# A change to a kernel

A Trainium2 kernel in raw Bass. Each change is traced through the code before it is run; then its result is given, and at the end why.

## The inputs

From the reference program:

~~~python
kernel_name = 'mk_adaln_ffn_d4_seqx_r8_2e5187'
~~~

The reference program's inputs, by name, type and shape:

~~~text
x: float32 [64, 32, 512]
cond_128: float32 [64, 128]
fside_S_0: float32 [32]
L0_cond_weight: float32 [32, 8, 9]
L0_cond_c_weight: float32 [32, 128]
L0_ffn_base_W: float32 [512, 512]
L0_ffn_gate_W: float32 [28, 512]
L0_ffn_lora_A: float32 [28, 8, 512]
L0_ffn_lora_B: float32 [28, 512, 8]
L1_cond_W0: float32 [128, 128]
L1_cond_b0: float32 [128]
L1_cond_W1: float32 [128, 128]
L1_cond_b1: float32 [128]
L1_cond_W2: float32 [128, 8]
L1_cond_b2: float32 [8]
L1_cond_weight: float32 [8, 32, 32, 1]
L1_cond_bias_k: float32 [8, 32]
L1_ffn_w: float32 [512, 512]
L1_ffn_b: float32 [512]
L2_cond_W0: float32 [128, 128]
L2_cond_b0: float32 [128]
L2_cond_W1: float32 [128, 128]
L2_cond_b1: float32 [128]
L2_cond_W2: float32 [128, 8]
L2_cond_b2: float32 [8]
L2_cond_weight: float32 [8, 32, 32, 1]
L2_cond_bias_k: float32 [8, 32]
L2_ffn_W_gate: float16 [1792, 512]
L2_ffn_W_up: float16 [1792, 512]
L2_ffn_W_down: float16 [512, 1792]
L3_cond_W0: float32 [128, 128]
L3_cond_b0: float32 [128]
L3_cond_W1: float32 [128, 128]
L3_cond_b1: float32 [128]
L3_cond_W2: float32 [128, 8]
L3_cond_b2: float32 [8]
L3_cond_weight: float32 [8, 32, 32, 1]
L3_cond_bias_k: float32 [8, 32]
L3_ffn_gate_w: float32 [513, 3]
L3_ffn_gate_b: float32 [3]
L3_ffn_w1: float32 [3, 512, 512]
L3_ffn_b1: float32 [3, 512]
L3_ffn_w2: float32 [3, 512, 512]
L3_ffn_b2: float32 [3, 512]
~~~

## The kernel

This version passes the check below. Parts that the changes do not touch are left out, as marked.

~~~python
from contextlib import ExitStack
import concourse.bass as bass
from concourse import mybir
F32 = mybir.dt.float32
F32R = mybir.dt.float32r
I32 = mybir.dt.int32
BF16 = mybir.dt.bfloat16
U32 = mybir.dt.uint32
ALU = mybir.AluOpType
ACT = mybir.ActivationFunctionType
AX = mybir.AxisListType
P = 128
BATCH, CH, D = 64, 32, 512
BPT = P // CH
TILES = BATCH // BPT
GT = 4
GROUPS = TILES // GT
GTOK = GT * P
KT = D // P
# ... lines 20 to 30 left out
COND_LAYERS = 3
# ... lines 32 to 36 left out
MT = M2 // P
# ... lines 38 to 42 left out
SLOTS, SINGLE, EARLY = BATCH // BPT, 14, 10
LAST = GROUPS - 1
# ... lines 45 to 48 left out
PASSES = [(t, k) for t in range(SINGLE) for k in "AB"] + [(t, k) for t in range(SINGLE, SLOTS) for k in "012"]
FIRST_PASS = [2 * t if t <= SINGLE else 2 * SINGLE + 3 * (t - SINGLE) for t in range(SLOTS + 1)]
class Chain:
    def __init__(self, eng, sem):
        self.eng, self.sem, self.base, self.k = eng, sem, 0, 0
    def begin(self, base):
        self.base, self.k = base, 0
    def link(self, ins):
        self.k += 1
        ins.then_inc(self.sem, 1)
        self.eng.wait_ge(self.sem, self.base + self.k)
def parts(a, b):
    (ah, al), (bh, bl) = a, b
    return ((ah, bh), (ah, bl), (al, bh))
def flags(code):
    return code % 2, code // 2
def build(nc, x_rows, x_taps, cond_t, fside, cw_t, conv_w, l0_w, l0_ga, l0_lb,
          mlp_w01, mlp_w2, mlp_b01, mlp_b2, mix_w, l1_w, l1_b,
          wg, wu, wd, gate_w, gate_w_last, gate_b, w1, b1, w2, b2, out):
    with ExitStack() as ctx:
        def sb(name, shape, dt, stack=ctx):
            return stack.enter_context(nc.sbuf_tensor(name, shape, dt))
        def sem(name):
            return ctx.enter_context(nc.semaphore(name))
        xd = nc.dram_tensor("xd", [TILES, P, D], F32, kind="Internal").ap()
        xd2 = nc.dram_tensor("xd2", [TILES * P, D], F32, kind="Internal").ap()
# ... lines 75 to 81 stand in the diff
            b1b = sb("b1b", [P, D], F32, st)
            biasb = sb("biasb", [P, BATCH], F32, st)
# ... lines 84 to 90 left out
        bdh = sb("bdh", [P, GT, P], F32R)
        bdl = sb("bdl", [P, GT, P], F32R)
        mask4 = sb("mask4", [P, BPT], F32)
        ident = sb("ident", [P, P], F32)
# ... lines 95 to 101 left out
        with ExitStack() as st:
# ... lines 103 to 128 left out
            wsc = sb("wsc", [P, 3, KT], F32, st)
# ... lines 130 to 178 left out
        xch = sb("xch", [P, 2, D], F32R)
        xcl = sb("xcl", [P, 2, D], F32R)
        tf = sb("tf", [P, KT, GTOK], F32)
# ... lines 182 to 187 left out
        th = sb("th", [P, KT, GTOK], F32R)
        tl = sb("tl", [P, KT, GTOK], F32R)
# ... lines 190 to 222 left out
        bank = [ctx.enter_context(nc.psum_tensor(f"bank{i}", [P, 512], F32)) for i in range(8)]
# ... lines 224 to 226 left out
        p_acc, p_pre = bank[4:8], bank[0:4]
# ... lines 228 to 234 stand in the diff
            sem(f"s_{n}") for n in "m1 g1 at att atc agc".split())
        s_sw, s_wqf, s_wqr, s_wqt, s_wqc = (sem(f"s_{n}") for n in "sw wqf wqr wqt wqc".split())
        ch_set = sem("ch_set")
        d_tap, d_xin, d_st1 = ([sem(f"d_{n}{i}") for i in range(2)] for n in "tap xin st1_".split())
        (s_taph, s_tapl, s_cv, s_cvs, s_tt, s_t0h, s_t0l, s_ga, s_gd, s_ge, s_hm, s_ht, s_hth, s_htl, s_base, s_y0,
         s_x1, s_x1h, s_x1l, s_x1b, s_bdf, s_bdh, s_bdl, s_cd1, s_c1, s_qb, s_qt, s_qtc, s_y1, s_yt, s_x2) = (
            sem(f"s1_{n}") for n in ("taph tapl cv cvs tt t0h t0l ga gd ge hm ht hth htl base y0 "
                                     "x1 x1h x1l x1b bdf bdh bdl cd1 c1 qb qt qtc y1 yt x2").split())
        ch_gate, ch_q = sem("ch_gate"), sem("ch_q")
        d_xc = [sem(f"d_xc{i}") for i in range(2)]
        d_bias, d_xres, d_st = sem("d_bias"), sem("d_xres"), sem("d_st")
        s_xch, s_xclp, s_xcld, s_gf, s_gh, s_gl, s_cond, s_tf, s_th, s_tld, s_tlp, s_res, s_tr2, s_te2 = (
            sem(f"s2_{n}") for n in "xch xclp xcld gf gh gl cond tf th tld tlp res tr2 te2".split())
        d_w2, d_raw = sem("d_w2"), sem("d_raw")
        d_late = [sem(f"d_late{i}") for i in range(2)]
        s_w3, s_w4 = sem("s_w3"), sem("s_w4")
        s_gate, s_up, s_sil, s_hf, s_hh, s_hl, s_down = (sem(f"s2_{n}") for n in "gate up sil hf hh hl down".split())
        d_b1, d_b2, d_tsd, d_gsd = (sem(f"d3_{n}") for n in "b1 b2 tsd gsd".split())
# ... lines 253 to 263 left out
        def _(sp):
# ... lines 265 to 287 left out
            sp.dma_start(b1b[:], l1_b.partition_broadcast(P)).then_inc(d_b1b, 16)
# ... lines 289 to 291 left out
            sp.dma_start(gwb[:], gate_w_last.partition_broadcast(P)).then_inc(d_l3, 16)
            sp.dma_start(gbb[:], gate_b.partition_broadcast(P)).then_inc(d_l3, 16)
            def store_agg(l):
                sp.wait_ge(s_agc, 3 * (l + 1))
                sp.dma_start(aggd[l * BATCH:(l + 1) * BATCH, :], aggs[:, l]).then_inc(d_agg, 16)
            def tables(l):
                sp.wait_ge(d_agg, 16 * (l + 1))
                mixed = aggd[l * BATCH:(l + 1) * BATCH, :].rearrange("(t b) n -> b t n", b=BPT)
                for b in range(BPT):
                    rows = slice(CH * b, CH * (b + 1))
                    dst = ag1[rows] if l == 0 else ag23[rows, (l - 1) * TILES:l * TILES]
                    sp.dma_start(dst, mixed[b, :, 0:AGW].rearrange("t (i o) -> i t o", i=CH)).then_inc(d_tab, 16)
                for b in range(BPT):
                    rows = slice(CH * b, CH * (b + 1))
                    sp.dma_start(bcol23[rows, (l - 1) * TILES:l * TILES] if l else bcol1[rows],
                                 mixed[b, :, AGW:AGB].rearrange("t o -> o t"),
                                 allow_slow_non_contiguous=True).then_inc(d_tab if l else d_cond, 16)
# ... lines 309 to 311 left out
            store_agg(1)
# ... lines 313 to 320 stand in the diff
                sp.dma_start(bias23[:].rearrange("p (b o) -> p b o", o=CH),
                             aggd[BATCH:GT * BPT + BATCH, AGW:AGB].partition_broadcast(P)).then_inc(d_bias, 16)
            for n in range(TILES):
                if n >= 2 and n + 3 < TILES:
# ... lines 325 to 333 stand in the diff
                    tables(n - 1)
# ... lines 335 to 341 left out
            sp.wait_ge(s_xclp, 2)
# ... lines 343 to 365 left out
            def store_rows(c):
# ... lines 367 to 369 left out
                sp.dma_start(gsd[c * GTOK:(c + 1) * GTOK].rearrange("(a p) n -> p a n", p=P), gt8[:],
                             allow_slow_non_contiguous=True).then_inc(d_gsd, 16)
# ... lines 372 to 401 left out
        def _(pool):
# ... lines 403 to 448 left out
            def x1_bias(t):
                if t == 0:
                    pool.wait_ge(d_b1b, 16)
# ... lines 452 to 454 left out
                nc.gpsimd.tensor_tensor(x1b[:, t % 2], x1[:], b1b[:], ALU.add).then_inc(s_x1b, 1)
# ... lines 456 to 463 left out
            def diag_rest(n):
                pool.wait_ge(s_gh, n + 1)
                nc.gpsimd.tensor_tensor(bdl[:], bdf[:], bdh[:].bitcast(F32), ALU.subtract).then_inc(s_gl, 1)
            def x_lo(c, j):
# ... lines 468 to 476 stand in the diff
                for dst, src in matrices:
                    pool.dma_start(dst[:, cols], src[:, cols]).then_inc(d_w2, 16)
            def step(t):
# ... lines 480 to 485 left out
                if t == 8:
                    pool.wait_ge(d_tab, 16 * 5 * BPT)
# ... lines 488 to 496 stand in the diff
                    pool.wait_ge(s_w0l, KT)
                    pool.wait_ge(s_gas, 2)
# ... lines 499 to 504 stand in the diff
                nc.gpsimd.tensor_scalar(dst, src, 1.0, 1.0, ALU.mult, ALU.mult).then_inc(done, 1)
            pool.wait_ge(d_ga, 16)
            rounded(gah[:], ga_raw[:], s_gas)
            pool.wait_ge(d_mix, 16)
            rounded(mixh[:, 0], mixr[:, 0], s_mix)
            tap_lo(1)
            pool.wait_ge(d_w0, 16)
            rounded(w0h[:, 2], w0_raw[:, 2], s_w0p)
            rounded(w0h[:, 3], w0_raw[:, 3], s_w0p)
            pool.wait_ge(s_mix, 2)
            pool.wait_ge(s_hm, 1)
# ... lines 516 to 518 left out
            pool.wait_ge(s_sw, 1)
            for k in range(KT):
                nc.gpsimd.tensor_scalar(w1_raw[:, k], w1_raw[:, k], wsc[:, 2, k:k + 1], MAGIC, ALU.mult, ALU.add).then_inc(s_wqf, 1)
# ... lines 522 to 527 left out
            for t in range(2, TILES):
# ... lines 529 to 536 stand in the diff
                at = W1_AT + e * 8 * D
                for half in range(2):
                    done = 8 * e + 4 * half
                    if done:
                        pool.wait_ge(s_w3, done)
                    pool.dma_start(raw3[:], w1[:, e, 2 * half:2 * half + 2]).then_inc(d_raw, 16)
                    pool.wait_ge(d_raw, 16 * (2 * e + half + 1))
                    for k in range(2):
                        hi = slice(at + (2 * half + k) * D, at + (2 * half + k + 1) * D)
                        nc.gpsimd.tensor_scalar(wda[:, hi], raw3[:, k], 1.0, 1.0, ALU.mult, ALU.mult).then_inc(s_w3, 1)
                    for k in range(2):
                        hi = slice(at + (2 * half + k) * D, at + (2 * half + k + 1) * D)
                        lo = slice(hi.start + KT * D, hi.stop + KT * D)
                        pool.wait_ge(s_w3, done + k + 1)
                        nc.gpsimd.tensor_tensor(wda[:, lo], raw3[:, k], wda[:, hi].bitcast(F32), ALU.subtract).then_inc(s_w3, 1)
            LATE_W = ([("w2", n) for n in range(6)] + [x for k in range(KT) for x in (("w2", 6 + k), ("w1", k))]
                      + [("w2", 10), ("w2", 11)])
            def late_load(n):
                kind, k = LATE_W[n]
                src = w2[:, k // FT, k % FT] if kind == "w2" else w1[:, 2, k]
                pool.dma_start(raw3[:, n % 2], src).then_inc(d_late[n % 2], 16)
            def late_split(n):
                kind, k = LATE_W[n]
                if kind == "w2":
                    pool.wait_ge(s_up, LAST * MT + k + 1)
                    hi, lo = wgr[:, k * D:(k + 1) * D], wur[:, k * D:(k + 1) * D]
                else:
                    pool.wait_ge(s_down, LAST * MT + KT + k + 1)
                    hi, lo = wda[:, k * D:(k + 1) * D], wda[:, (KT + k) * D:(KT + k + 1) * D]
                pool.wait_ge(d_late[n % 2], 16 * (n // 2 + 1))
                nc.gpsimd.tensor_scalar(hi, raw3[:, n % 2], 1.0, 1.0, ALU.mult, ALU.mult).then_inc(s_w4, 1)
                pool.wait_ge(s_w4, 2 * n + 1)
                nc.gpsimd.tensor_tensor(lo, raw3[:, n % 2], hi.bitcast(F32), ALU.subtract).then_inc(s_w4, 1)
                if n + 2 < len(LATE_W):
                    pool.wait_ge(s_w4, 2 * n + 2)
                    late_load(n + 2)
            def constants():
# ... lines 574 to 587 left out
                def blocks(m, op, base, step, channel):
# ... lines 589 to 616 left out
            for s in range(1, LAST):
                pool.wait_ge(s_cond, (s + 1) * GT)
# ... lines 619 to 624 left out
            pool.wait_ge(s_cond, GROUPS * GT)
# ... lines 626 to 628 left out
            late_load(0)
# ... lines 630 to 636 stand in the diff
                    diag_full(TILES + LAST * GT)
# ... lines 638 to 642 left out
            def gather_t(t):
                pool.wait_ge(s_idx, 1 if t < EARLY else 2)
                pool.wait_ge(d_tsd, 16 * (LAST if t < EARLY else GROUPS))
                if t == 2:
                    pool.wait_ge(s_gl, 2 * GROUPS)
# ... lines 648 to 650 left out
            def gather_g(t):
                pool.wait_ge(d_gsd, 16 * (LAST if t < EARLY else GROUPS))
                if t >= 4:
                    pool.wait_ge(s_hw, FIRST_PASS[t - 3])
                nc.gpsimd.indirect_dma_start(xgg[:, t % 4], None, table(gsd, t), row(t)).then_inc(d_gg[t % 4], 16)
            def gather_b(t):
                pool.wait_ge(d_st, 16 * (LAST if t < EARLY else GROUPS))
# ... lines 658 to 668 left out
            def scatter(t):
                pool.wait_ge(s_out, t + 1)
# ... lines 671 to 679 stand in the diff
            gather_t(2)
# ... lines 681 to 684 left out
            for t in range(SLOTS - 1):
                scatter(t)
                if t + 2 < SLOTS:
# ... lines 688 to 697 left out
        def _(act):
# ... lines 699 to 761 left out
            def integers_t(t):
                act.wait_ge(s_qt, t + 1)
                if t >= 1:
                    act.wait_ge(s_y1, t)
                nc.scalar.activation(qt[:].rearrange("p a n -> p (a n)"), p_qt[:].bitcast(BF16)[:, 0:D],
                                     ACT.Copy).then_inc(s_qtc, 1)
# ... lines 768 to 779 left out
            def x_hi(c, j, k, wait_cond=True):
                act.wait_ge(d_xc[j % 2], k)
                if wait_cond:
                    act.wait_ge(s_cond, c * GT + j - 1)
                nc.scalar.activation(xch[:, j % 2], xc[:, j % 2], ACT.Copy).then_inc(s_xch, 1)
            def diag_hi(n):
                act.wait_ge(s_gf, n + 1)
                nc.scalar.activation(bdh[:], bdf[:], ACT.Copy).then_inc(s_gh, 1)
            def t_hi():
                for kt in range(KT):
                    act.wait_ge(s_tf, kt + 1)
# ... lines 791 to 803 stand in the diff
                    act.wait_ge(s_lg, (c - 1) * GT)
                nc.scalar.activation(tf[:, j], bank[3][:], ACT.Identity,
                                     bias=bcol23[:, c * GT + j:c * GT + j + 1]).then_inc(s_te2, 1)
            def step(t):
# ... lines 808 to 813 left out
                    tap_hi(t + 2)
# ... lines 815 to 820 stand in the diff
                hidden_hi(t)
# ... lines 822 to 835 left out
            nc.scalar.activation(identb[:], ident[:], ACT.Copy).then_inc(s_atc, 1)
# ... lines 837 to 840 left out
            nc.scalar.activation(lbh[:], lb_raw[:], ACT.Copy).then_inc(s_lbs, 1)
# ... lines 842 to 855 left out
            for t in range(2, TILES):
# ... lines 857 to 865 stand in the diff
                act.wait_ge(s_res, (c + 1) * GT)
                if j < 2:
                    act.wait_ge(s_cond, (c + 2) * GT)
                else:
                    act.wait_ge(s_c3, c * GT + j - 1)
                nc.scalar.activation(xch[:, j % 2], xres[:, j], ACT.Copy).then_inc(s_x3h, 1)
            def x3_last_hi(k):
                act.wait_ge(s_res, LAST * GT + k + 1)
                if k >= 1:
                    act.wait_ge(s_c3, LAST * GT + k)
                nc.scalar.activation(xlh[:], xres[:, GT - 1 - k], ACT.Copy).then_inc(s_x3h, 1)
            def rows_out(c, k):
                act.wait_ge(s_c3, c * GT + k + 1)
# ... lines 879 to 885 stand in the diff
                nc.scalar.activation(tf[:, j], bank[2 if c == LAST else 3][:], ACT.Identity,
                                     bias=bcol23[:, TILES + c * GT + j:TILES + c * GT + j + 1]).then_inc(s_te, 1)
# ... lines 888 to 942 left out
            def functions(p):
                kind = PASSES[p][1]
                act.wait_ge(s_s1, p + 1)
                if p >= 2:
                    act.wait_ge(s_hw, p - 1)
                if kind != "1":
                    nc.scalar.activation(f1[:, p % 2], s1[:, p % 2], ACT.Tanh, scale=1.0 if kind in "A0" else 0.5).then_inc(s_f1, 1)
                if kind in "AB1":
                    nc.scalar.activation(f2[:, p % 2], s1[:, p % 2], ACT.Gelu).then_inc(s_f2, 1)
            def bias_products(t):
                if t == 0:
                    act.wait_ge(d_b2, 16)
                    act.wait_ge(s_gf, 2 * GROUPS)
# ... lines 956 to 966 left out
                for dst, src, g in zip(prods, rows_, gates):
                    nc.scalar.activation(dst, src, ACT.Copy, scale=xgg[:, t % 4, g:g + 1]).then_inc(s_prod, 1)
# ... lines 969 to 992 stand in the diff
            rows = [act.value_load(idx[CH * q:CH * q + 1, SLOTS - 1:SLOTS], min_val=0, max_val=(BATCH - 1) * CH) for q in (2, 3)]
            act.wait_ge(d_out[0], 16 * SLOTS // 2)
            act.wait_ge(d_out[1], 16 * (SLOTS // 2 - 1))
            act.wait_ge(s_out, SLOTS)
            for q, at in zip((2, 3), rows):
                act.dma_start(out.rearrange("t p d -> (t p) d")[bass.ds(at, CH), :],
                              ob[CH * q:CH * (q + 1), (SLOTS - 1) % 2]).then_inc(d_end, 16)
            act.wait_ge(d_end, 16 * BPT)
        @block.vector
        def _(dve):
# ... lines 1003 to 1060 left out
            def absmax(t):
                dve.wait_ge(s_c1, t + 1)
                v.tensor_reduce(sx[:, 0:1], c1[:], AX.X, ALU.max, apply_absolute_value=True).then_inc(ch_q, 1)
            def scale(t):
                quant_done(t, 1)
                v.tensor_scalar(sx[:, 1:2], sx[:, 0:1], 1.0 / QMAX, QEPS, ALU.mult, ALU.max).then_inc(ch_q, 1)
            def inverse(t):
                quant_done(t, 2)
                v.reciprocal(sx[:, 2:3], sx[:, 1:2]).then_inc(ch_q, 1)
            def rounded(t):
                quant_done(t, 3)
                v.tensor_scalar(c1[:], c1[:], sx[:, 2:3], MAGIC, ALU.mult, ALU.add).then_inc(ch_q, 1)
            def integers(t):
                quant_done(t, 4)
                if t >= 1:
                    dve.wait_ge(s_qt, t)
# ... lines 1077 to 1083 stand in the diff
            def hidden_lo(t):
                dve.wait_ge(s_hth, t + 1)
                v.tensor_tensor(hts[:, 1].rearrange("p b n -> p (b n)"), p_ht,
                                hts[:, 0].rearrange("p b n -> p (b n)").bitcast(F32), ALU.subtract).then_inc(s_htl, 1)
            def gating(t, q):
                dve.wait_ge(s_ga, t + 1)
                v.tensor_copy(lg[:], p_ga[:, ER:ER + E0]).then_inc(ch_gate, 1)
                if q is not None:
                    scale(q)
# ... lines 1093 to 1097 left out
                v.tensor_tensor(gs[:, 3:4], mx8[:, 1:2], mx8[:, 0:1], ALU.subtract).then_inc(s_gd, 1)
# ... lines 1099 to 1156 left out
            v.tensor_tensor(lbl[:], lb_raw[:], lbh[:].bitcast(F32), ALU.subtract).then_inc(s_lbs, 1)
# ... lines 1158 to 1163 left out
            def quantised(t):
                absmax(t)
                scale(t)
                inverse(t)
                rounded(t)
                integers(t)
            def x_lo(c, tiles=(2, 3)):
                for j in tiles:
# ... lines 1172 to 1200 stand in the diff
            route = Chain(dve, ch_rt)
            blend = Chain(dve, ch_b)
# ... lines 1203 to 1208 left out
            def logits(c, k, experts=range(E3)):
# ... lines 1210 to 1217 left out
                if E3 - 1 in experts:
                    v.tensor_reduce(rt[:, ABS + j:ABS + j + 1], tf[:, j], AX.X, ALU.add, apply_absolute_value=True).then_inc(s_lg, 1)
            def shares(c):
# ... lines 1221 to 1226 left out
                for e in range(E3):
                    ins = v.tensor_scalar(col(RB + GT * e), col(TMP + 16), gwb[:, e:e + 1], gbb[:, e:e + 1], ALU.mult, ALU.add)
# ... lines 1229 to 1235 stand in the diff
                v.tensor_tensor(col(TMP + 28), col(TMP + 20), c_, ALU.max)
                route.link(v.tensor_tensor(col(TMP + 32), col(TMP + 20), c_, ALU.min))
                v.tensor_tensor(col(TMP + 36), col(TMP + 24), col(TMP + 32), ALU.max)
                route.link(v.tensor_tensor(col(TMP + 40), col(TMP + 24), c_, ALU.min))
# ... lines 1240 to 1245 stand in the diff
                v.tensor_tensor(ab, a0, b0, ALU.is_ge)
                v.tensor_tensor(ac, a0, c0, ALU.is_ge)
                route.link(v.tensor_tensor(bc, b0, c0, ALU.is_ge))
                route.link(v.tensor_scalar(col(NG, 12), col(G, 12), -1.0, 1.0, ALU.mult, ALU.add))
                for n, (x, y) in enumerate(((ab, ac), (nab, bc), (nac, nbc))):
                    v.tensor_tensor(col(I1 + GT * n), x, y, ALU.mult)
                for n, (x, y) in enumerate(((nab, nac), (ab, nbc), (ac, bc))):
                    ins = v.tensor_tensor(col(MISS + GT * n), x, y, ALU.mult)
                route.link(ins)
                route.link(v.tensor_tensor(col(NG, 12), col(I1, 12), col(MISS, 12), ALU.add))
                v.tensor_scalar(col(I2, 12), col(NG, 12), -1.0, 1.0, ALU.mult, ALU.add).then_inc(s_miss, 1)
            def route_two(c):
                dve.wait_ge(s_ee, c + 1)
                dve.wait_ge(s_miss, c + 1)
                route.link(v.tensor_scalar(col(TMP + 20), col(EE), 1.0, None, ALU.add))
                route.link(v.tensor_tensor(col(TMP + 24), col(TMP + 20), col(EE + 4), ALU.add))
                route.link(v.scalar_tensor_tensor(col(TMP + 28), col(TMP + 24), 1e-8, col(TMP + 20), ALU.mult, ALU.add))
                route.link(v.reciprocal(col(TMP + 32), col(TMP + 28)))
                route.link(v.tensor_tensor(col(TMP + 36), col(EE), col(TMP + 32), ALU.mult))
                v.tensor_tensor(three(G), three(I1), col(TMP + 32).unsqueeze(1).to_broadcast([P, E3, GT]), ALU.mult)
                route.link(v.tensor_tensor(three(NG), three(I2), col(TMP + 36).unsqueeze(1).to_broadcast([P, E3, GT]), ALU.mult))
                route.link(v.tensor_tensor(col(GA, 12), col(G, 12), col(NG, 12), ALU.add))
                if c >= 1:
                    dve.wait_ge(d_gsd, 16 * c)
                g = [col(GA + GT * e) for e in range(E3)]
                v.tensor_tensor(col(TMP + 44), g[1], col(MISS), ALU.mult)
                route.link(v.tensor_tensor(col(TMP + 48), g[1], col(MISS + 2 * GT), ALU.mult))
                v.tensor_copy(gt8[:, :, A0], g[0])
                v.tensor_copy(gt8[:, :, A1], col(TMP + 44))
                v.tensor_copy(gt8[:, :, B1], col(TMP + 48))
                v.tensor_scalar(gt8[:, :, B2], g[2], 0.5, None, ALU.mult)
                v.tensor_copy(gt8[:, :, G1], g[1])
                v.tensor_copy(gt8[:, :, G2], g[2])
                v.tensor_tensor(gt8[:, :, GF], g[0], col(TMP + 44), ALU.add)
                v.tensor_tensor(gt8[:, :, GS], g[2], col(TMP + 48), ALU.add).then_inc(s_gates, 1)
# ... lines 1281 to 1340 left out
            for s in range(GROUPS):
                c = s - 1
                for m in range(MT):
# ... lines 1344 to 1347 left out
                    v.tensor_tensor(hf[:, m % 2], p_pre[(2 * m + 1) % 3][:], sil[:, m % 2], ALU.mult).then_inc(s_hf, 1)
                    dve.wait_ge(s_hh, s * MT + m + 1)
                    v.tensor_tensor(hl[:, m % HSLOTS], hf[:, m % 2], hh[:, m % HSLOTS].bitcast(F32), ALU.subtract).then_inc(s_hl, 1)
                    if s >= 1 and 3 <= m < 7:
# ... lines 1352 to 1357 stand in the diff
                    if s >= 1 and m == 9:
# ... lines 1359 to 1363 left out
                    if s < LAST and MT - GT < m < MT - 1:
                        x_lo(s + 1, (m - (MT - GT) + 1,))
# ... lines 1366 to 1368 left out
            def tokens_lo(t):
                dve.wait_ge(s_xth, t + 1)
                v.tensor_tensor(xcl[:, t % 2], bank[3][:], xch[:, t % 2].bitcast(F32), ALU.subtract).then_inc(s_xtl, 1)
            def x3_lo(k):
                dve.wait_ge(s_x3h, LAST * GT + k + 1)
                v.tensor_tensor(xll[:], xres[:, GT - 1 - k], xlh[:].bitcast(F32), ALU.subtract).then_inc(s_x3l, 1)
            def b1_add(p, v1, v2):
                kind = PASSES[p][1]
# ... lines 1377 to 1385 left out
            def activated(p):
                t, kind = PASSES[p]
                a, b, h, x = f1[:, p % 2], f2[:, p % 2], hw[:, p % 2], s1[:, p % 2]
                def gate(n):
                    return xgg[:, t % 4, n:n + 1]
                tanhs = sum(k != "1" for _, k in PASSES[:p + 1])
                gelus = sum(k in "AB1" for _, k in PASSES[:p + 1])
                if p == FIRST_PASS[t]:
                    dve.wait_ge(d_gg[t % 4], 16 * (t // 4 + 1))
                if kind != "1":
                    dve.wait_ge(s_f1, tanhs)
                if p >= 2:
                    dve.wait_ge(s_tr, p - 1)
                if kind == "A":
                    blend.link(v.tensor_scalar(a, a, gate(A0), None, ALU.mult))
                    dve.wait_ge(s_f2, gelus)
                    v.scalar_tensor_tensor(h, b, gate(A1), a, ALU.mult, ALU.add).then_inc(s_hw, 1)
                elif kind == "B":
                    v.scalar_tensor_tensor(a, a, 1.0, x, ALU.add, ALU.mult)
                    dve.wait_ge(s_f2, gelus)
                    blend.link(v.tensor_scalar(b, b, gate(B1), None, ALU.mult))
                    v.scalar_tensor_tensor(h, a, gate(B2), b, ALU.mult, ALU.add).then_inc(s_hw, 1)
                elif kind == "0":
                    v.tensor_scalar(h, a, gate(A0), None, ALU.mult).then_inc(s_hw, 1)
                elif kind == "1":
                    dve.wait_ge(s_f2, gelus)
                    v.tensor_scalar(h, b, gate(G1), None, ALU.mult).then_inc(s_hw, 1)
                else:
                    blend.link(v.scalar_tensor_tensor(a, a, 1.0, x, ALU.add, ALU.mult))
                    v.tensor_scalar(h, a, gate(B2), None, ALU.mult).then_inc(s_hw, 1)
            def tile_out(t):
                dve.wait_ge(s_dn, FIRST_PASS[t + 1])
# ... lines 1418 to 1422 left out
            for p, (t, kind) in enumerate(PASSES):
                if p == FIRST_PASS[t] and t < SINGLE:
                    dve.wait_ge(s_idx, 1 if t < EARLY else 2)
                    lacks = flags(dve.value_load(meta[0:1, t:t + 1], min_val=0, max_val=2))
# ... lines 1427 to 1438 stand in the diff
                    x3_lo(0)
# ... lines 1440 to 1444 left out
                    shares(LAST)
# ... lines 1446 to 1461 stand in the diff
        def _(pe):
            mm = nc.tensor.matmul
            def conv(t):
# ... lines 1465 to 1468 left out
                for s in range(SHIFTS):
                    for w, x in parts((cvh[:, s], cvl[:, s]), (taph[:, :, s:s + P], tapl[:, :, s:s + P])):
# ... lines 1471 to 1566 left out
            def integers_t(t):
                pe.wait_ge(s_qb, t + 1)
                if t == 0:
                    pe.wait_ge(s_wqc, KT)
                else:
                    pe.wait_ge(s_qtc, t)
                for k in range(KT):
                    last = nc.tensor.transpose(p_qt[:].bitcast(BF16)[:, k * P:(k + 1) * P], qb[:, k * P:(k + 1) * P], identb[:])
                last.then_inc(s_qt, 1)
            def linear1(t):
# ... lines 1577 to 1582 stand in the diff
            def weights_t():
                pe.wait_ge(s_wqr, KT)
                pe.wait_ge(s_agc, 9)
                for k in range(KT):
                    for o in range(KT):
# ... lines 1588 to 1593 stand in the diff
                    mixed(1)
                if t + 1 < TILES:
# ... lines 1596 to 1601 stand in the diff
                if t + 1 < TILES:
# ... lines 1603 to 1622 left out
                step(t)
# ... lines 1624 to 1633 stand in the diff
                        cols = slice(kt * P, (kt + 1) * P)
                        xp = (xch[:, j % 2, cols], xcl[:, j % 2, cols])
# ... lines 1636 to 1641 stand in the diff
                    pe.wait_ge(s_xclp, c * 2 + j + 1)
                else:
                    pe.wait_ge(s_xcld, c * 2 + j - 1)
                if j:
                    pe.wait_ge(s_te2, (c - 1) * GT + j)
                elif c == 1:
# ... lines 1648 to 1650 left out
                for k, (w, y) in enumerate(parts((bdh[:, j], bdl[:, j]), (xch[:, j % 2], xcl[:, j % 2]))):
                    last = mm(bank[3][:], w, y, start=(k == 0), stop=(k == 2))
                last.then_inc(s_cond, 1)
            def features_t(c):
                pe.wait_ge(s_te2, c * GT)
                for kt in range(KT):
                    for j in range(GT):
                        last = nc.tensor.transpose(p_pre[kt][:, j * P:(j + 1) * P], tf[:, j, kt * P:(kt + 1) * P], ident[:])
# ... lines 1659 to 1667 stand in the diff
            integers_t(n - 2)
            mix1(n - 1)
            linear1(n - 2)
            hidden(n)
# ... lines 1672 to 1679 stand in the diff
                if m == 0 and first_:
                    pe.wait_ge(s_yt, TILES)
                pe.wait_ge(s_hl, s * MT + m + 1)
                for j in range(GT):
                    for n, h in enumerate((hh, hl)):
                        last = mm(p_acc[j][:], h[:, m % HSLOTS, j * P:(j + 1) * P], wda[:, m * D:(m + 1) * D],
                                  start=(m == 0 and n == 0), stop=(m == MT - 1 and n == 1), skip_group_check=True)
                last.then_inc(s_down, 1)
            def cond3(c, j):
# ... lines 1689 to 1691 left out
                    j = GT - 1 - j
# ... lines 1693 to 1699 stand in the diff
                    pe.wait_ge(s_te, n)
                x = (xlh[:], xll[:]) if c == LAST else (xch[:, j % 2], xcl[:, j % 2])
                for k, (w, y) in enumerate(parts((bdh[:, j], bdl[:, j]), x)):
                    last = mm(out_[:], w, y, start=(k == 0), stop=(k == 2))
                last.then_inc(s_c3, 1)
            def router_sums(c):
                ps = bank[2 if c == LAST else 3]
                pe.wait_ge(s_lg, (c + 1) * GT)
                mm(ps[:, 0:GT], mvis[:], rt[:, ABS:ABS + GT], start=True, stop=True)
                mm(ps[:, GT:2 * GT], mtxt[:], rt[:, ABS:ABS + GT], start=True, stop=True)
                mm(ps[:, 32:44], first[:], rt[:, LL:LL + 12], start=True, stop=True).then_inc(s_rsum, 1)
            def class_rows(c):
                ps = bank[2 if c == LAST else 3]
                pe.wait_ge(s_miss, c + 1)
                for j in range(GT):
                    at = 60 - BPT * (c * GT + j)
                    last = mm(ps[0:BATCH, 48:51], selw[:, at:at + BATCH],
                              rt[:, MISS:MISS + 12].rearrange("p (e j) -> p e j", e=E3)[:, :, j], start=(j == 0), stop=(j == GT - 1))
                last.then_inc(s_cls, 1)
# ... lines 1719 to 1746 left out
            def pre3(p, at):
                t, kind = PASSES[p]
# ... lines 1749 to 1758 left out
                for k in range(KT):
                    cols = slice(k * P, (k + 1) * P)
# ... lines 1761 to 1773 left out
            def down3(p, at):
                t, kind = PASSES[p]
# ... lines 1776 to 1786 left out
                for k in range(FT):
                    cols = slice(k * P, (k + 1) * P)
# ... lines 1789 to 1792 left out
            for s in range(GROUPS):
# ... lines 1794 to 1796 left out
                for m in range(MT):
                    for w, done, b in ((wgr, s_gate, 0), (wur, s_up, 1)):
# ... lines 1799 to 1802 left out
                        for kt in range(KT):
                            if m == 0 and b == 0:
                                wait_t(s, kt)
                            for n, x in enumerate((th, tl)):
                                last = mm(p_pre[(2 * m + b) % 3][:], w[:, (m * KT + kt) * P:(m * KT + kt + 1) * P], x[:, kt],
                                          start=(kt == 0 and n == 0), stop=(kt == KT - 1 and n == 1))
                        last.then_inc(done, 1)
                        if s == 0 and (m, b) == (1, 1):
# ... lines 1811 to 1825 stand in the diff
                    if s == LAST and m == 11:
# ... lines 1827 to 1835 left out
            for p, (t, kind) in enumerate(PASSES):
                if p == FIRST_PASS[t] and t < SINGLE:
# ... lines 1838 to 1841 left out
                elif t >= SINGLE:
                    e = int(kind)
                    at1[p], at2[p] = (W1_AT, W1_AT + 8 * D, 0)[e], e * KT * D
# ... lines 1845 to 1851 stand in the diff
                if p >= 1:
# ... lines 1853 to 1855 left out
                if p == 11:
                    router_sums(LAST)
                if p == 13:
                    class_rows(LAST)
# ... lines 1860 to 1944 left out
~~~

## The check

Each version is built for the chip and then run in the instruction-level simulator with its race detector on. The run must end, and the outputs must be finite and agree with the reference within bounds. A version can fail by a data race, a semaphore race, a deadlock, NaN or inf, wrong values, a read of memory that it has not written, or a refusal by the build. The simulator fills memory that was never written with NaN and refuses most reads of bytes that still belong to an earlier tile. The race detector takes semaphore waits and drains, with what follows from them, as order. Queue order serves between TensorE's matmuls and transposes, except in the row-tile case below; on another engine it does not order a compute instruction's write after an earlier compute instruction's read, whatever the distance. It also counts as data races, when nothing orders them, two engines on one PSUM bank and 32-partition quadrant, reads included; two matmuls from different row tiles of one tiling mode into one bank and quadrant; and two Pool instructions in which different Q7 cores both read or both write the same 16 partitions, the cores being counted from each operand's start partition. A wait on an engine's compute instruction covers its earlier compute instructions. Most reads of SBUF or PSUM bytes last written under another tensor's name are refused, padding included.

## Change 1, to the kernel above

~~~diff
--- before.py
+++ after.py
@@ -75,7 +75,6 @@
         tsd = nc.dram_tensor("tsd", [TILES * P, D], F32, kind="Internal").ap()
         gsd = nc.dram_tensor("gsd", [TILES * P, 8], F32, kind="Internal").ap()
         aggd = nc.dram_tensor("aggd", [COND_LAYERS * BATCH, AGB], F32, kind="Internal").ap()
-        swd = nc.dram_tensor("swd", [KT, P], F32, kind="Internal").ap()
         xc = sb("xc", [P, 2, D], F32)
         with ExitStack() as st:
             swb = sb("swb", [P, D], F32, st)
@@ -228,7 +227,8 @@
         d_cond, d_mlp, d_mix, d_conv, d_ga, d_w0, d_lb, d_w1, d_l3 = (
             sem(f"d_{n}") for n in "cond mlp mix conv ga w0 lb w1 l3".split())
         s_mix, s_w0p = sem("s_mix"), sem("s_w0p")
-        d_sw, d_swb, d_agg, d_tab, d_b1b = (sem(f"d_{n}") for n in "sw swb agg tab b1b".split())
+        d_agg, d_tab, d_b1b = (sem(f"d_{n}") for n in "agg tab b1b".split())
+        s_swt, s_swb = sem("s_swt"), sem("s_swb")
         s_const, s_junk = sem("s_const"), sem("s_junk")
         s_cvw, s_gas, s_w0s, s_w0l, s_lbs = (sem(f"s_{n}") for n in "cvw gas w0s w0l lbs".split())
         s_m1, s_g1, s_at, s_att, s_atc, s_agc = (
@@ -313,8 +313,6 @@
             store_agg(2)
             load_tap(4)
             load_xin(2)
-            sp.wait_ge(s_sw, 1)
-            sp.dma_start(swd.rearrange("k p -> p k"), wsc[:, 1, :], allow_slow_non_contiguous=True).then_inc(d_sw, 16)
             def load_xc(row, j):
                 sp.dma_start(xc[:, j % 2], xd[row + j]).then_inc(d_xc[j % 2], 16)
             def load_bias():
@@ -325,9 +323,6 @@
                     load_tap(n + 3)
                 if n >= 2 and n + 1 < TILES:
                     load_xin(n + 1)
-                if n == 2:
-                    sp.wait_ge(d_sw, 16)
-                    sp.dma_start(swb[:], swd.rearrange("k p -> (k p)").partition_broadcast(P)).then_inc(d_swb, 16)
                 if n >= 3:
                     store_x2(n - 3)
                 if n in (2, 3):
@@ -468,9 +463,8 @@
                 pool.wait_ge(s_xch, c * GT + j + 1)
                 nc.gpsimd.tensor_tensor(xcl[:, j % 2], xc[:, j % 2], xch[:, j % 2].bitcast(F32), ALU.subtract).then_inc(s_xclp, 1)
             def t_lo():
-                for kt in (0, 2):
-                    pool.wait_ge(s_th, kt + 1)
-                    nc.gpsimd.tensor_tensor(tl[:, kt], tf[:, kt], th[:, kt].bitcast(F32), ALU.subtract).then_inc(s_tlp, 1)
+                pool.wait_ge(s_th, 2)
+                nc.gpsimd.tensor_tensor(tl[:, 1], tf[:, 1], th[:, 1].bitcast(F32), ALU.subtract).then_inc(s_tlp, 1)
             W2_COLS = KT * M2 // W2_CHUNKS
             def load_w2(q, matrices):
                 cols = slice(q * W2_COLS, (q + 1) * W2_COLS)
@@ -488,9 +482,6 @@
                     diag_full(0)
                 if t == 10:
                     diag_rest(0)
-                if t == TILES - 2:
-                    x_lo(0, 0)
-                    x_lo(0, 1)
                 if t == 2:
                     pool.wait_ge(d_agg, 16 * COND_LAYERS)
                     pool.wait_ge(s_wqt, 4)
@@ -499,6 +490,10 @@
                     pool.wait_ge(s_lbs, 2)
                     pool.wait_ge(s_atc, 1)
                 load_w2((t - 2) // 2, ((wgr, wg), (wur, wu)) if t % 2 else ((wda, wd),))
+                if t == TILES - 2:
+                    pool.wait_ge(s_hm, t + 1)
+                    x_lo(0, 0)
+                    x_lo(0, 1)
                 x_after_1(t - 2)
             tap_lo(0)
             def rounded(dst, src, done):
@@ -529,8 +524,8 @@
                 step(t)
             diag_lo(TILES - 1)
             x1_lo(TILES - 1)
+            t_lo()
             x1_bias(TILES - 1)
-            t_lo()
             x_after_1(TILES - 2)
             x_after_1(TILES - 1)
             def split3(e):
@@ -630,7 +625,7 @@
             late_load(1)
             for j in range(GT):
                 x3_lo(LAST - 1, j)
-            for n in range(len(LATE_W) - 1):
+            for n in range(len(LATE_W) - 2):
                 late_split(n)
                 if n == 6:
                     pool.wait_ge(s_c3, LAST * GT)
@@ -671,9 +666,10 @@
                 nc.gpsimd.indirect_dma_start(out.rearrange("t p d -> (t p) d"), row(t), ob[:, t % 2], None).then_inc(d_out[t % 2], 16)
             gather_t(0)
             gather_g(0)
-            late_split(len(LATE_W) - 1)
+            late_split(len(LATE_W) - 2)
             gather_t(1)
             gather_g(1)
+            late_split(len(LATE_W) - 1)
             pool.wait_ge(s_w4, 2 * len(LATE_W))
             gather_b(0)
             gather_b(1)
@@ -791,13 +787,13 @@
                     nc.scalar.activation(th[:, kt], tf[:, kt], ACT.Copy).then_inc(s_th, 1)
             def t_hi_p(c):
                 for kt in range(KT):
-                    act.wait_ge(s_tr2, (c - 1) * KT + kt + 1)
+                    act.wait_ge(s_tr2, KT - 1 + (c - 1) * KT + kt + 1)
                     nc.scalar.activation(th[:, kt], p_pre[kt][:], ACT.Copy).then_inc(s_th, 1)
             def rows2_out(c, j):
                 act.wait_ge(s_cond, c * GT + j + 1)
                 if j == 0 and c == 1:
-                    act.wait_ge(s_tlp, 2)
-                    act.wait_ge(s_tld, 2)
+                    act.wait_ge(s_tlp, 1)
+                    act.wait_ge(s_tld, 3)
                     act.wait_ge(d_tab, 16 * 5 * BPT)
                 elif j == 0:
                     act.wait_ge(d_tsd, 16 * (c - 1))
@@ -815,6 +811,9 @@
                 if t == TILES - 2:
                     x_hi(0, 0, 16, False)
                     x_hi(0, 1, 16, False)
+                if t == 2:
+                    act.wait_ge(s_swt, 1)
+                    nc.scalar.activation(swb[:], bank[6][:], ACT.Copy).then_inc(s_swb, 1)
                 integers_t(t - 2)
                 if t == TILES - 1:
                     mixed1(t - 1)
@@ -857,9 +856,9 @@
                 step(t)
             x_hi(0, 2, 32)
             x_hi(0, 3, 32)
-            integers_t(TILES - 2)
             x1_hi(TILES - 1)
             diag_hi1(TILES - 1)
+            integers_t(TILES - 2)
             t_hi()
             mixed1(TILES - 1)
             def x3_hi(c, j):
@@ -879,7 +878,7 @@
                 act.wait_ge(d_tab, 16 * 5 * BPT)
                 j = GT - 1 - k if c == LAST else k
                 if c < LAST:
-                    act.wait_ge(s_tr2, (c + 1) * KT)
+                    act.wait_ge(s_tr2, KT - 1 + (c + 1) * KT)
                 elif k == 0:
                     act.wait_ge(d_tsd, 16 * LAST)
                     act.wait_ge(s_lg, LAST * GT)
@@ -969,24 +968,26 @@
             tokens_hi(0)
             nc.scalar.activation(rt[:, 192:193], ones[:, 0:1], ACT.Gelu)
             for p, (t, kind) in enumerate(PASSES):
-                if p + 1 == FIRST_PASS[t + 1] and t + 1 < SLOTS:
+                if p == 0:
+                    functions(p)
+                if p == FIRST_PASS[t] and t + 1 < SLOTS:
                     tokens_hi(t + 1)
                 if p >= 1:
                     hidden3_hi(p - 1)
-                functions(p)
+                    functions(p)
+                if p == 0:
+                    x3_last_hi(0)
+                if 2 <= p < 2 + GT:
+                    rows_out(LAST, p - 2)
+                if 2 <= p < 1 + GT:
+                    x3_last_hi(p - 1)
                 if p == 1:
                     bias_products(0)
                 if p == 2:
                     bias_products(1)
                 if p == FIRST_PASS[t] + 1 and t + 1 < SLOTS and t:
                     bias_products(t + 1)
-                if p == 0:
-                    x3_last_hi(0)
-                if 2 <= p < 2 + GT:
-                    rows_out(LAST, p - 2)
-                if 2 <= p < 1 + GT:
-                    x3_last_hi(p - 1)
-                if p == 12:
+                if p == 16:
                     route_exp(LAST)
             hidden3_hi(len(PASSES) - 1)
             act.wait_ge(s_idx, 2)
@@ -1077,7 +1078,7 @@
                 v.tensor_scalar(qb[:], c1[:], MAGIC, QMAX, ALU.subtract, ALU.min).then_inc(s_qb, 1)
             def scaled_back(t):
                 dve.wait_ge(s_y1, t + 1)
-                dve.wait_ge(d_swb, 16)
+                dve.wait_ge(s_swb, 1)
                 if t >= 1:
                     dve.wait_ge(s_x2, t)
                 v.scalar_tensor_tensor(yt[:], p_y1[:], sx[:, 1:2], swb[:], ALU.mult, ALU.mult).then_inc(s_yt, 1)
@@ -1172,29 +1173,37 @@
                     dve.wait_ge(s_xch, c * GT + j + 1)
                     v.tensor_tensor(xcl[:, j % 2], xc[:, j % 2], xch[:, j % 2].bitcast(F32), ALU.subtract).then_inc(s_xcld, 1)
             def t_rows():
-                dve.wait_ge(s_cond, GT)
                 dve.wait_ge(d_bias, 16)
                 def lo(kt):
                     dve.wait_ge(s_th, kt + 1)
                     v.tensor_tensor(tl[:, kt], tf[:, kt], th[:, kt].bitcast(F32), ALU.subtract).then_inc(s_tld, 1)
                 for kt in range(KT):
+                    if kt < KT - 1:
+                        dve.wait_ge(s_tr2, kt + 1)
+                    else:
+                        dve.wait_ge(s_cond, GT)
                     v.tensor_tensor(tf[:, kt], p_pre[kt][:], bias23[:], ALU.add).then_inc(s_tf, 1)
                     if kt == 2:
-                        lo(1)
+                        lo(0)
+                lo(2)
                 lo(3)
             def t_lo_p(c):
                 for kt in range(KT):
                     dve.wait_ge(s_th, c * KT + kt + 1)
                     v.tensor_tensor(tl[:, kt], p_pre[kt][:], th[:, kt].bitcast(F32), ALU.subtract).then_inc(s_tld, 1)
-            def residual(c, done, value):
+            def residual(c, done, value, pieces=(3, 2, 1, 0)):
                 dve.wait_ge(done, value)
                 dve.wait_ge(d_xres, (c + 1) * 16)
-                for j in (3, 2, 1, 0):
+                for j in pieces:
                     v.tensor_tensor(xres[:, j], p_acc[j][:], xres[:, j], ALU.add).then_inc(s_res, 1)
-            quantised(TILES - 2)
+            absmax(TILES - 2)
+            scale(TILES - 2)
+            inverse(TILES - 2)
             x_lo(0, (2,))
+            rounded(TILES - 2)
+            x_lo(0, (3,))
             row_sum_0(TILES - 1)
-            x_lo(0, (3,))
+            integers(TILES - 2)
             t_rows()
             scaled_back(TILES - 2)
             quantised(TILES - 1)
@@ -1229,7 +1238,7 @@
                 route.link(ins)
                 v.tensor_tensor(col(LL, 12), col(LL, 12), col(RB, 12), ALU.add)
                 route.link(v.tensor_tensor(col(LL + 12, 12), ps[:, 32:44], col(RB, 12), ALU.add))
-            def others(c):
+            def differences(c):
                 a, b, c_ = (col(LL + GT * e) for e in range(E3))
                 v.tensor_tensor(col(TMP + 20), a, b, ALU.max)
                 route.link(v.tensor_tensor(col(TMP + 24), a, b, ALU.min))
@@ -1240,6 +1249,7 @@
                 v.tensor_tensor(rt[:, DD:DD + 8].rearrange("p (q j) -> p q j", q=2),
                                 rt[:, TMP + 36:TMP + 44].rearrange("p (q j) -> p q j", q=2),
                                 col(TMP + 28).unsqueeze(1).to_broadcast([P, 2, GT]), ALU.subtract).then_inc(s_dd, 1)
+            def others(c):
                 a0, b0, c0 = (col(LL + 12 + GT * e) for e in range(E3))
                 ab, ac, bc = (col(G + GT * n) for n in range(3))
                 nab, nac, nbc = (col(NG + GT * n) for n in range(3))
@@ -1352,6 +1362,7 @@
                         logits(c, m - 3)
                     if s >= 1 and m == 7:
                         shares(c)
+                        differences(c)
                         others(c)
                     if s >= 1 and m == 8:
                         route_two(c)
@@ -1427,12 +1438,15 @@
                     v1, v2 = lacks[0] * D, 2 * D - lacks[1] * D
                 b1_add(p, v1, v2)
                 if p == 0:
-                    residual(LAST, s_down, GROUPS * MT)
-                if p + 1 == FIRST_PASS[t + 1] and t + 1 < SLOTS:
+                    activated(p)
+                    residual(LAST, s_down, GROUPS * MT, (3,))
+                if p == FIRST_PASS[t] and t + 1 < SLOTS:
                     tokens_lo(t + 1)
+                if p == 0:
+                    residual(LAST, s_down, GROUPS * MT, (2, 1, 0))
                 if p >= 1:
                     hidden3_lo(p - 1)
-                activated(p)
+                    activated(p)
                 if p >= 2 and p - 1 == FIRST_PASS[PASSES[p - 2][0] + 1]:
                     tile_out(PASSES[p - 2][0])
                 if p == 0:
@@ -1446,16 +1460,17 @@
                 if p == 12:
                     others(LAST)
                 if p == 13:
-                    route_two(LAST)
-                if p == 13:
                     classes(LAST)
                     remaining()
                 if p == 14:
                     order_one(1)
                 if p == 15:
                     order_two()
+                    differences(LAST)
                 if p == 16:
                     indices(1)
+                if p == 17:
+                    route_two(LAST)
             hidden3_lo(len(PASSES) - 1)
             tile_out(SLOTS - 1)
         @block.tensor
@@ -1577,6 +1592,8 @@
                 pe.wait_ge(s_qtc, t + 1)
                 if t >= 1:
                     pe.wait_ge(s_yt, t)
+                else:
+                    pe.wait_ge(s_swb, 1)
                 for k in range(KT):
                     last = mm(p_y1[:], qt[:, k], wq[:, k], start=(k == 0), stop=(k == KT - 1))
                 last.then_inc(s_y1, 1)
@@ -1588,6 +1605,12 @@
                         last = nc.tensor.transpose(bank[6 - k // 2][:].bitcast(BF16)[:, (k % 2) * D + o * P:(k % 2) * D + (o + 1) * P],
                                                    wq_rows[:, o, k * P:(k + 1) * P], identb[:])
                     last.then_inc(s_wqt, 1)
+            def scales_t():
+                pe.wait_ge(s_sw, 1)
+                pe.wait_ge(s_wqc, KT)
+                for k in range(KT):
+                    last = nc.tensor.transpose(bank[6][:, k * P:(k + 1) * P], wsc[:, 1, k:k + 1].to_broadcast([P, P]), ident[:])
+                last.then_inc(s_swt, 1)
             def step(t):
                 router(t)
                 if t == 1:
@@ -1596,6 +1619,8 @@
                     conv(t + 1)
                 if t == 1:
                     mixed(2)
+                if t == 2:
+                    scales_t()
                 base(t)
                 if t >= 2:
                     integers_t(t - 2)
@@ -1624,10 +1649,7 @@
             def cond(tiles, last_tile=False):
                 pe.wait_ge(s_gl, 1)
                 for j in tiles:
-                    if j < 2:
-                        pe.wait_ge(s_xclp, j + 1)
-                    else:
-                        pe.wait_ge(s_xcld, j - 1)
+                    pe.wait_ge(s_xclp, j + 1)
                     for kt in (0, 1, 3, 2):
                         if j == 0 and kt == 2 and last_tile:
                             pe.wait_ge(s_htl, TILES)
@@ -1636,6 +1658,18 @@
                         for n, (x, w) in enumerate(parts(xp, (bdh[:, j], bdl[:, j]))):
                             last = mm(p_pre[kt][:, j * P:(j + 1) * P], x, w, start=(n == 0), stop=(n == 2))
                     last.then_inc(s_cond, 1)
+            def cond_late(blocks):
+                pe.wait_ge(s_xcld, 2)
+                for kt in blocks:
+                    cols = slice(kt * P, (kt + 1) * P)
+                    for j in (2, 3):
+                        xp = (xch[:, j % 2, cols], xcl[:, j % 2, cols])
+                        for n, (x, w) in enumerate(parts(xp, (bdh[:, j], bdl[:, j]))):
+                            last = mm(p_pre[kt][:, j * P:(j + 1) * P], x, w, start=(n == 0), stop=(n == 2))
+                    if kt < KT - 1:
+                        last.then_inc(s_tr2, 1)
+                    else:
+                        last.then_inc(s_cond, 2)
             def cond2(c, j):
                 pe.wait_ge(s_gl, 2 * c)
                 if j < 2:
@@ -1659,9 +1693,11 @@
                     last.then_inc(s_tr2, 1)
             def wait_t(c, kt):
                 if c:
-                    pe.wait_ge(s_tld, 2 + (c - 1) * KT + kt + 1)
+                    pe.wait_ge(s_tld, 3 + (c - 1) * KT + kt + 1)
+                elif kt == 1:
+                    pe.wait_ge(s_tlp, 1)
                 else:
-                    pe.wait_ge(s_tld if kt % 2 else s_tlp, kt // 2 + 1)
+                    pe.wait_ge(s_tld, kt if kt else 1)
             n = TILES - 1
             router(n)
             base(n)
@@ -1672,8 +1708,9 @@
             pe.wait_ge(s_x1, n)
             cond((0, 1), True)
             lora(n)
+            cond_late((0, 1))
             integers_t(n - 1)
-            cond((2, 3))
+            cond_late((2, 3))
             linear1(n - 1)
             mix1(n)
             def down2(s, m, first_=False):
@@ -1693,7 +1730,7 @@
                 pe.wait_ge(s_gl, min(2 * c + 3, 2 * GROUPS))
                 pe.wait_ge(s_x3l, n + 1)
                 if c < LAST:
-                    pe.wait_ge(s_tld, 2 + (c + 1) * KT)
+                    pe.wait_ge(s_tld, 3 + (c + 1) * KT)
                 elif n == c * GT:
                     pe.wait_ge(s_sil, GROUPS * MT)
                 if n > c * GT:
@@ -1811,15 +1848,19 @@
                             integers_t(TILES - 1)
                         if s == 0 and (m, b) == (2, 0):
                             linear1(TILES - 1)
+                        if s == LAST and (m, b) == (8, 0):
+                            router_sums(c)
+                        if s == LAST and (m, b) == (9, 0):
+                            class_rows(c)
                     if s >= 1 and 2 <= m < 6:
                         cond3(c, m - 2)
                     if s < LAST and m >= MT - GT:
                         cond2(s + 1, m - (MT - GT))
                     if m >= LAG2:
                         down2(s, m - LAG2, s == 0)
-                    if s >= 1 and m == 7:
+                    if 1 <= s < LAST and m == 7:
                         router_sums(c)
-                    if s >= 1 and m == 8:
+                    if 1 <= s < LAST and m == 8:
                         class_rows(c)
                     if s == LAST and m == 10:
                         ranks(0)
@@ -1845,7 +1886,7 @@
                 pre3(p, at1[p])
                 if p == 0:
                     down2(LAST, MT - 1)
-                if p + 1 == FIRST_PASS[t + 1] and t + 1 < SLOTS:
+                if p == FIRST_PASS[t] and t + 1 < SLOTS:
                     tokens_t(t + 1)
                 if 2 <= p < 2 + GT:
                     cond3(LAST, p - 2)
~~~

### Trace

1. Hunks in order.
- `swd`, `d_sw` and `d_swb` go, with both sp DMAs. `s_swt` and `s_swb` arrive.
- Pool `t_lo` handles kt 1 only. `x_lo(0, 0/1)` moves behind `load_w2` and a wait on `s_hm`; `t_lo` moves before `x1_bias`.
- The last two `late_split` calls are interleaved with the gathers.
- ACT: `s_tr2` offsets +3; `rows2_out` waits 1/3; swb copied from bank 6; `integers_t(14)` after `x1_hi`/`diag_hi1`.
- ACT pass loop: `tokens_hi(t+1)` at the first pass of t; `route_exp(LAST)` at p 16.
- DVE: `t_rows` per block, split quantise, residual pieces, `differences` split off, `route_two(LAST)` at p 17.
- PE: `scales_t`, `cond_late`, `wait_t`, offsets 3, router calls at (8,0) and (9,0) for s == LAST, tokens earlier.

2. swb values. `transpose(bank[6][:, k*P:(k+1)*P], wsc[:, 1, k:k+1].to_broadcast([P, P]), ident)` gives out[i, j] = wsc[j, 1, k]. The old DMA pair gave swb[:, k*128+p] = wsc[p, 1, k]. These are equal. Everything is fp32, four 128-column blocks are 2048 bytes, one bank, and no block accumulates. The zero step is an element step within the partition. Values close.

3. Bank 6 order. `weights_t` writes banks 6 and 5; `scales_t` waits `s_wqc, KT`. ACT reads bank 6 after `s_swt` 1. Could the next PE write collide with that read? `linear1(0)` gained `pe.wait_ge(s_swb, 1)`. `integers_t(0)` waits only `s_qb` and `s_wqc`, so p_qt would have to be another bank. Its definition is left out; the guard in `linear1` fits p_y1 as bank 6 and p_qt as bank 5.

4. Does `scales_t` deadlock? ACT's copy sits before its `integers_t(0)`, which already needed `s_qt` 1, and that needed `s_wqc` 4. If ACT makes the s_wqc copies, they precede the new wait. The s_wqc increments are in left-out lines. If they sat behind `base(2)` on DVE there would be a cycle; nothing printed shows that.

5. wsc lies in the inner stack. Who overwrites it? The pool's t = 2 waits never included `d_sw`, so the old DMA read was equally unordered with the first chunk. From t = 3 the chain is `x_after_1(0)`, scaled_back(0), `s_swb`, `s_swt`, so later overwriting stays behind the read. `wait_ge(s_sw, 1)` orders its producer. Closed.

6. `cond_late`. `cond((0,1))` brings s_cond to 2. ACT `x_hi(0,2)` waits 1 and `x_hi(0,3)` waits 2. DVE writes xcl, giving s_xcld 1 and 2, both before DVE `integers(14)`. PE waits s_xcld 2, writes banks 0 and 1 (s_tr2 1, 2), then `integers_t(14)` needs s_qb 15, which DVE issues before `t_rows` and after row_sum_0(15). row_sum_0 is unseen, but x1 for tile 15 follows `lora(n)`, which PE issues earlier. Then come banks 2 (s_tr2 3) and 3 (s_cond +2 = 4). DVE reads bank 0 while PE writes bank 1: different banks. No cycle is printed.

7. Is `then_inc(s_cond, 2)` legal on a matmul? The Trainium skill's key constraints give compute semaphores an increment of 1, stated against 16 for DMA. All s_cond increments are PE's. A waiter at 3 passes at 4 with both tiles complete. Whether a builder check rejects 2 is not shown in any printed line; this stays a small risk of refusal.

8. tl counts. DVE lo order is 0, 2, 3: s_tld 1, 2, 3; pool kt 1: s_tlp 1. `wait_t(0, kt)` waits tld 1, tlp 1, tld 2, tld 3, which matches. lo(0) waits `s_th` 1, lo(2) 3, lo(3) 4; pool waits 2. The gate matmul at m 0 writes bank 0 after tld 1, and lo(0) follows the DVE reads of banks 0, 1 and 2. Bank 1 and bank 2 are next, also read. For c ≥ 1, 3 + (c-1)*4 + kt + 1 agrees with three initial increments, and cond3's 3 + (c+1)*4 too. s_tr2: three initial plus four per group; both ACT waits have KT-1. `rows2_out` waits 1 and 3 before overwriting tf. Closed.

9. End of phase 1. ACT `x1_hi(15)` needs x1, from base and lora. Pool: x1_lo(15), then t_lo on s_th 2, needing tf 0 and 1, which need s_tr2 2. PE reaches that before `mix1(15)`. x1_bias(15) later is pool-only. Pool `s_hm` 15 in step 14: s_hm's producer is unseen; the hidden value of tile 14 should not need x_after_1(12). No closing line is printed.

10. LAST router. At (8,0) the gate index is 16, bank 1, last used by index 13, released by hf(6). DVE at m 7 has done hf(7) before `shares`. So PE reaches `router_sums`. `class_rows` at (9,0): index 18, bank 0, last index 15, released by hf(7); s_miss comes at DVE m 7. hf(9) comes later. No deadlock. Each insertion follows a closed group. `class_rows` writes bank 3 only after s_miss, past DVE's reads. Closed.

11. Late weights. LATE_W has 6+8+2 = 16 entries; the loop does 0..13, then 14, 15, in order, so s_w4 2n counts hold and `late_load(n+2)` is unchanged. gather_t(1) waits s_idx and d_tsd, neither needing split 15.

12. Tokens. At p = FIRST_PASS[t], PE issues pre3(p) then tokens_t(t+1). The slot (t+1)%2 was last read by tile t-1, whose pre3 came earlier; ACT waits on the transpose, and a wait covers PE's earlier instructions. xcl follows s_xth. Could the gather lag? gather_t 0, 1, 2 are issued up front; if tile 3 is gathered in the iteration after scatter(0) at the latest, tokens(T+1) needs tile_out(T-2) at most, at pass FIRST_PASS[T-1]+1, before FIRST_PASS[T]. No cycle; had the gather been at t+2 it would hang, but gather_t(2) is already printed outside the loop.

13. p = 0. PE: pre3(0), down2 (s_down 56), tokens_t(1). ACT: functions(0), tokens_hi(1), x3_last_hi(0). DVE: b1_add, activated(0), residual 3 (s_res 13), tokens_lo(1), residual 2, 1, 0. All advance. activated(0) now writes hw before the wait for s_down 56. If hw lay over hh or hl, that would race with down2. hw's allocation is left out, so this is open.

14. Router of LAST. shares, others at 12, differences at 15, route_exp at 16, route_two at 17. s_dd at DVE 15 feeds ACT 16; s_ee feeds DVE 17. ACT functions(17) follows route_exp, so no inversion. d_gsd 64 is needed by gather_g(10), whose values are first read at p 19; s_idx 2 comes at p 16, and tokens for tile 10 at p 18. route_two reads I1, I2, MISS; whether `classes`, `order_one` or `order_two` write those columns or LL is left out. The TMP writes in `differences` follow linked reads. The final dd read is ordered by s_dd and s_ee before TMP+20 is rewritten.

15. Weighing. Every printed count was re-based consistently, and no printed cycle or collision was found. The riskiest new access is ACT's read of bank 6 against linear1(0), closed by `pe.wait_ge(s_swb, 1)`. Open: hw's placement (race), routing columns held to p 17 (values), s_wqc and s_hm positions (hang), increment 2 (build). The forecast is a pass.

Verdict before the run: it passes the check (chance of passing: 75 in 100).

### Result

The version failed with a semaphore race.

~~~text
SemaphoreRace: SP (I-97) waits for semaphore $111 d_agg >= 32, which can be met by SP (I-85) (incremented it to 32) and also by SP (I-87) (incremented it to 48): on hardware the wait may pass after either.
~~~

## Trying a fix

SP's wait for `d_agg >= 32` is the one in `tables(1)`, called at n == 2: `16 * (l + 1)` with l = 1. The increment to 32 (I-85) is that of `store_agg(1)`, the one to 48 (I-87) that of `store_agg(2)`. SP issues both before the loop, so layer 2's increments may fill the count before layer 1's rows have landed. The deleted `sp.wait_ge(d_sw, 16)` stood just before this call, on a DMA issued after both stores; likely its completion ordered them. Removing the scale transfer removed that wait too. A repair must leave no issued `d_agg` increment uncounted. Waiting for all COND_LAYERS stores does so without restoring the DMA. `tables(0)` keeps 16, since it likely precedes `store_agg(1)`; `tables(2)` already waits for 48.

~~~diff
--- before.py
+++ after.py
@@ -296,5 +296,5 @@
                 sp.dma_start(aggd[l * BATCH:(l + 1) * BATCH, :], aggs[:, l]).then_inc(d_agg, 16)
             def tables(l):
-                sp.wait_ge(d_agg, 16 * (l + 1))
+                sp.wait_ge(d_agg, 16 * (COND_LAYERS if l else 1))
                 mixed = aggd[l * BATCH:(l + 1) * BATCH, :].rearrange("(t b) n -> b t n", b=BPT)
                 for b in range(BPT):
~~~

At n == 2 the wait becomes 48, the total of the three stores, so no uncounted increment of `d_agg` remains and layer 1's rows have landed. No cycle arises: `store_agg(2)` is issued by SP itself before the loop. The remaining risk is a second fault that this one hid: something else the `d_sw` or `s_sw` waits ordered on SP, the unseen bank of `p_qt`, the placement of `hw`, or the routing columns. A pass is more likely than not. Chance of passing: 70 in 100.

The patched version passed the check.

The run confirms that waiting for all three stores closes the race; the patched version was not run on a chip. The patch cures the fault; `tables(1)`, and what SP issues after it, now also wait for the third store. "A repair must leave no issued `d_agg` increment uncounted" is too strong: a wait for 32 placed before `store_agg(2)` would also serve. The place of `tables(0)` was a guess at left-out lines.

## Why change 1 failed

On one semaphore, a partial total shows which DMAs have landed only if the increments left out of the count are ordered after the wait or after the counted ones. By the Trainium skill's DMA page, with two DMAs in flight on one semaphore the later one's engine completions can fill the count. On a chip, `tables(1)` could then read layer-1 rows of `aggd` that have not landed.

Before the change, the `d_sw` wait likely protected the call. The same page has a completion increment land only after the earlier writes of its own DMA engine, so that wait covers the stores only on the engines that the `swd` DMA used.

The trace in hindsight. Step 1 recorded that `swd` and `d_sw` go, "with both sp DMAs", but no step listed what the waits on them ordered. Step 5 considered `d_sw` only for the lifetime of wsc, and steps 2 to 4 only the replacement on PE and ACT. The trace treated the wait on a removed transfer as serving that transfer alone.

The printed `store_agg(2)`, the deleted wait after it and `tables(n - 1)` under `if n in (2, 3):` were enough to raise the question.

Step 15's "no printed cycle or collision was found" therefore rested on an incomplete walk: changed counts were re-based, but the unchanged `d_agg` wait was not rechecked. Step 7's doubt about `then_inc(s_cond, 2)` is answered for this check, since the patched version keeps that line and passes. The open doubts of steps 9, 13 and 14 did not stop the patched version either.

To carry over. When a change deletes a DMA and the wait on it, recheck the waits that came after the deleted one, on that engine or through a semaphore on another, for partial totals of a semaphore that several DMAs in flight increment. A partial total is safe where each increment that it leaves out is ordered after the wait or after the increments that it counts; otherwise waiting for the full total or supplying such an order makes it safe.
